# A change to a kernel

A Trainium2 kernel in raw Bass. Each change is traced through the code before it is run; then its result is given, and at the end why.

## The inputs

From the reference program:

~~~python
kernel_name = 'mk_conv_seq_d4_conv_nchw256_r4_36d872'
~~~

The reference program's inputs, by name, type and shape:

~~~text
x: float32 [4, 64, 16, 16]
L0_conv_Wq: float32 [32, 64]
L0_conv_bq: float32 [32]
L0_conv_Wk: float32 [32, 64]
L0_conv_bk: float32 [32]
L0_conv_Wv: float32 [64, 64]
L0_conv_bv: float32 [64]
L1_conv_Wf: float32 [8, 64]
L1_conv_bf: float32 [8]
L1_conv_Wg: float32 [8, 64]
L1_conv_bg: float32 [8]
L1_conv_Wh: float32 [64, 64]
L1_conv_bh: float32 [64]
L1_conv_gamma: float32 [1]
L2_conv_Wq: float32 [64, 64]
L2_conv_Wk: float32 [64, 64]
L2_conv_Wv: float32 [64, 64]
L2_conv_gamma: float32 [1]
L3_conv_gn_w: float32 [64]
L3_conv_gn_b: float32 [64]
L3_conv_qkv_w: float32 [192, 64]
L3_conv_qkv_b: float32 [192]
L3_conv_proj_w: float32 [64, 64]
L3_conv_proj_b: float32 [64]
L3_conv_gproj_w: float32 [64, 64]
L3_conv_gproj_b: float32 [64]
~~~

## The kernel

This version passes the check below.

~~~python
from contextlib import ExitStack
import numpy as np
import concourse.bass as bass
from concourse import mybir
B, C, N = 4, 64, 256
PAIRS = 2
P = 128
HALF = N // 2
HID0 = 32
HID1 = 8
HEADS, HD = 8, 8
GROUP = 2
KINDS1 = 4
KINDS3 = 3
Q_LOW = (2, 3)
K_LOW = (1, 3)
QUAD = 32
MAXROW = KINDS3 * HD
HPG = P // QUAD
EPS = 1e-5
VALUES0 = 4
GROUPS = [
    [("w0", P), ("cols", 16)],
    [("ident", P), ("w1", P), ("wv1", P), ("vb1", P)],
    [("nq2", P), ("nk2", P), ("wv2", P), ("fold", C), ("gavg", P)],
    [("wq3", P), ("wk3", P), ("wv3", P), ("vb3", P), ("wg3", P), ("wp3", P)],
    [("wv0", P), ("vb0", P)],
]
COLS = ["b0", "b1", "low1", "gamma1", "gamma2", "bq3", "bk3", "ones_rows",
        "gn_w", "gn_b", "proj_b", "gproj_b", "minus_ones_rows"]
def places():
    at, where, spans = 0, {}, []
    for group in GROUPS:
        first = at
        for name, width in group:
            where[name] = (at, width)
            at += width
        spans.append((first, at))
    return where, spans, at
def conv_attention_chain(nc: bass.Bass, x: bass.AP, pack: bass.AP, out: bass.AP):
    f32, f32r = mybir.dt.float32, mybir.dt.float32r
    ALU, ACT, AX = mybir.AluOpType, mybir.ActivationFunctionType, mybir.AxisListType
    where, spans, width = places()
    x_pairs = x.rearrange("(p b) c h w -> p (b c) (h w)", p=PAIRS)
    out_pairs = out.rearrange("(p b) c h w -> p (b c) (h w)", p=PAIRS)
    R = range(PAIRS)
    UNITS = 4 * PAIRS
    with ExitStack() as ctx:
        def sb(name, shape, dt=f32):
            return ctx.enter_context(nc.sbuf_tensor(name, shape, dt))
        def pair_sb(name, shape, dt=f32):
            return [sb(f"{name}{p}", shape, dt) for p in R]
        def pair_sem(name):
            return [ctx.enter_context(nc.semaphore(f"{name}{p}")) for p in R]
        W = sb("W", [P, width])
        def w(name):
            a, n = where[name]
            return W[:, a:a + n]
        def col(name):
            a = where["cols"][0] + COLS.index(name)
            return W[:, a:a + 1]
        ident = w("ident")
        ident_r = sb("ident_r", [P, P], f32r)
        idle = sb("idle", [P, N], f32r)
        low_bias1 = sb("low_bias1", [P, 1])
        feature_bias = sb("feature_bias", [P, 2])
        X = pair_sb("X", [P, N])
        Qs = pair_sb("Q", [P, N])
        K0s = pair_sb("K0", [2 * HID0, N])
        A2 = sb("A2", [P, P])
        V = pair_sb("V", [P, 2, P])
        VS = pair_sb("VS", [P, 2, P])
        M1 = pair_sb("M1", [P, N], f32r)
        F1 = pair_sb("F1", [C, N], f32r)
        G1 = pair_sb("G1", [C, N], f32r)
        NM = [[sb(f"NM{p}{b}", [P, 2]) for b in range(2)] for p in R]
        SUM = [[sb(f"SUM{p}{b}", [P, 2]) for b in range(2)] for p in R]
        RS = [[sb(f"RS{p}{b}", [P, 2]) for b in range(2)] for p in R]
        E = [[sb(f"E{p}{b}", [P, 2, N]) for b in range(2)] for p in R]
        ET = [[sb(f"ET{p}{b}", [P, 2, N]) for b in range(2)] for p in R]
        ST6 = pair_sb("ST6", [P, 6])
        MV = pair_sb("MV", [P, 2])
        GM = pair_sb("GM", [P, 8])
        half_pow = sb("half_pow", [P, 1])
        XN = pair_sb("XN", [P, N])
        QH, QL = pair_sb("QH", [P, N], f32r), pair_sb("QL", [P, N], f32r)
        KH, KL = pair_sb("KH", [P, N], f32r), pair_sb("KL", [P, N], f32r)
        sel = {k: sb(f"sel_{k}", [P, HEADS, QUAD], f32r) for k in ("qh", "ql", "kh", "kl")}
        QKS = [sb(f"QKS{i}", [P, 2, N], f32r) for i in range(4)]
        QSA = [sb(f"QSA{i}", [P, N], f32r) for i in range(2)]
        NM3 = [sb(f"NM3{i}", [P, 2, HPG]) for i in range(2)]
        AUGW = [sb(f"AUGW{i}", [P, 2, P], f32r) for i in range(2)]
        E3 = [sb(f"E3{i}", [P, HPG, 2, N]) for i in range(2)]
        VA = pair_sb("VA", [P, 2, 2, HEADS, QUAD])
        OS = [sb(f"OS{i}", [P, 2, N]) for i in range(2)]
        R3 = [sb(f"R3{i}", [P, 4, HPG]) for i in range(2)]
        ON = pair_sb("ON", [P, 2, 2, C])
        OT = pair_sb("OT", [P, N])
        Y = pair_sb("Y", [P, N])
        PS = [ctx.enter_context(nc.psum_tensor(f"PS{p}", [P, 2048], f32)) for p in R]
        bank_a = [PS[p][:, 0:512] for p in R]
        bank_b = [PS[p][:, 512:1024] for p in R]
        bank_c = [PS[p][:, 1024:1536] for p in R]
        bank_d = [PS[p][:, 1536:2048] for p in R]
        s_low, s_high = PS[0][:, 0:1024], PS[1][:, 1024:2048]
        t_banks, mix_bank, turn_bank = PS[1][:, 0:1024], bank_c[0], bank_a[0]
        stack_bank = bank_d[0]
        t_late = PS[1][:, 1024:2048]
        turn_late, back_late, spare_late = bank_b[1], bank_c[1], bank_d[1]
        x_loaded = pair_sem("x_loaded")
        w_loaded = [ctx.enter_context(nc.semaphore(f"w_loaded{g}")) for g in range(len(GROUPS))]
        prep_vector = ctx.enter_context(nc.semaphore("prep_vector"))
        idle_set = ctx.enter_context(nc.semaphore("idle_set"))
        prep_pool = ctx.enter_context(nc.semaphore("prep_pool"))
        q_made, k_made, v_made = pair_sem("q_made"), pair_sem("k_made"), pair_sem("v_made")
        q_out, k_out, v_out = pair_sem("q_out"), pair_sem("k_out"), pair_sem("v_out")
        a2_made = ctx.enter_context(nc.semaphore("a2_made"))
        a2_out = ctx.enter_context(nc.semaphore("a2_out"))
        high_out = pair_sem("high_out")
        scores = pair_sem("scores")
        maxima = pair_sem("maxima")
        exps = pair_sem("exps")
        recips = pair_sem("recips")
        divided = pair_sem("divided")
        turned = pair_sem("turned")
        turned_out = pair_sem("turned_out")
        turned_out1 = pair_sem("turned_out1")
        mixed = pair_sem("mixed")
        x_new = pair_sem("x_new")
        stat = pair_sem("stat")
        group_mean, rstd, xn_out, gfeat_made = (pair_sem(n) for n in
                                                ("group_mean", "rstd", "xn_out", "gfeat_made"))
        q_high, q_low, k_high, k_low = (pair_sem(n) for n in ("q_high", "q_low", "k_high", "k_low"))
        stacked, stack_out, scores3, maxima3, max_high, max_parts = (
            ctx.enter_context(nc.semaphore(n)) for n in
            ("stacked", "stack_out", "scores3", "maxima3", "max_high", "max_parts"))
        aug_made, aug_out, scores_t, exps3, mixed3 = (
            ctx.enter_context(nc.semaphore(n)) for n in
            ("aug_made", "aug_out", "scores_t", "exps3", "mixed3"))
        o_out, o_out_v, turned3, recips3, on_out = (
            ctx.enter_context(nc.semaphore(n))
            for n in ("o_out", "o_out_v", "turned3", "recips3", "on_out"))
        back_made, ot_out, proj_made = (
            ctx.enter_context(nc.semaphore(n)) for n in ("back_made", "ot_out", "proj_made"))
        y_out, stored = pair_sem("y_out"), pair_sem("stored")
        def rows_of_maxima(u):
            return AUGW[u % 2][:, :, :].rearrange("q h (j r) -> q h j r", r=QUAD)
        def t_of(u, two):
            return t_late if two == 1 and u >= 6 else t_banks
        def mix_of(u):
            if u == 6:
                return bank_b[0][:, 0:N]
            if u == 7:
                return bank_a[1][:, 0:N]
            return mix_bank[:, u % 2 * N:(u % 2 + 1) * N]
        def score_banks(u, two):
            return s_low if two == 0 or u == 0 else s_high
        block = ctx.enter_context(nc.Block())
        @block.sync
        def _(sp):
            for p in R:
                sp.dma_start(X[p][:, :], x_pairs[p]).then_inc(x_loaded[p], 16)
            for g, (a, z) in enumerate(spans):
                if g not in (0, VALUES0):
                    sp.dma_start(W[:, a:z], pack[:, a:z]).then_inc(w_loaded[g], 16)
            for p in R:
                sp.wait_ge(y_out[p], 1)
                sp.dma_start(out_pairs[p], Y[p][:, :]).then_inc(stored[p], 16)
            for p in R:
                sp.wait_ge(stored[p], 16)
        ZEROED = 2 * PAIRS + len(sel) + 1
        PREPARED = ZEROED + PAIRS + 1 + 2 * KINDS3
        @block.gpsimd
        def _(pool):
            for p in R:
                pool.memset(AUGW[p][:, :, :].bitcast(f32), 0.0).then_inc(prep_pool, 1)
                pool.memset(VA[p][:, :, :, :, :], 0.0).then_inc(prep_pool, 1)
            for k in sel:
                pool.memset(sel[k][:, :, :].bitcast(f32), 0.0).then_inc(prep_pool, 1)
            pool.memset(half_pow[:, :], -0.5).then_inc(prep_pool, 1)
            pool.wait_ge(prep_pool, ZEROED)
            for p in R:
                pool.memset(VA[p].rearrange("t h b e r -> t (h b e) r")[:, :, HD:HD + 1], 1.0)\
                    .then_inc(prep_pool, 1)
            pool.wait_ge(w_loaded[1], 16)
            pool.wait_ge(w_loaded[2], 16)
            pool.tensor_copy(ident_r[:, :], ident).then_inc(prep_pool, 1)
            fold = w("fold").rearrange("p (h d) -> p h d", d=HD)
            for side, low in (("q", Q_LOW), ("k", K_LOW)):
                for kind in range(KINDS3):
                    part = side + ("l" if kind in low else "h")
                    pool.tensor_copy(sel[part][:, :, kind * HD:(kind + 1) * HD], fold)\
                        .then_inc(prep_pool, 1)
            def group_rstd(p):
                pool.wait_ge(stat[p], 5)
                pool.tensor_tensor(GM[p][:, 3:4], GM[p][:, 2:3], half_pow[:, :], ALU.pow)\
                    .then_inc(rstd[p], 1)
            def parts_of_maxima(u):
                rows, maxima_u = rows_of_maxima(u), NM3[u % 2][:, :, :]
                pool.wait_ge(maxima3, 2 * u + 2)
                if u >= 2:
                    pool.wait_ge(aug_made, u - 1)
                pool.tensor_copy(rows[:, :, :, MAXROW], maxima_u).then_inc(max_high, 1)
                pool.wait_ge(max_high, u + 1)
                pool.tensor_tensor(rows[:, :, :, MAXROW + 1], maxima_u,
                                   rows[:, :, :, MAXROW].bitcast(f32), ALU.subtract)\
                    .then_inc(max_parts, 1)
            group_rstd(0)
            group_rstd(1)
            for u in range(UNITS):
                parts_of_maxima(u)
        @block.tensor
        def _(pe):
            def keep_clock(n, bank):
                for _ in range(n):
                    pe.matmul(bank[:, 0:N], idle[:, 0:P], idle[:, :], start=True, stop=True)
            def halves(t, rows, half):
                return t[rows, half * HALF:(half + 1) * HALF]
            def values(layer, tokens, p):
                if layer == 0:
                    pe.wait_ge(w_loaded[VALUES0], 16)
                for half in range(2):
                    mm = pe.matmul(bank_c[p][:, half * P:(half + 1) * P],
                                   tokens[:, half * HALF:(half + 1) * HALF], w(f"wv{layer}"),
                                   start=True, stop=True)
                mm.then_inc(v_made[p], 1)
            def project(layer, p):
                if layer == 0:
                    pe.wait_ge(x_loaded[p], 16)
                    if p == 0:
                        pe.wait_ge(w_loaded[0], 16)
                else:
                    if p == 0:
                        pe.wait_ge(w_loaded[layer], 16)
                    pe.wait_ge(x_new[p], layer)
                if layer == 2 and p == 0:
                    pe.wait_ge(a2_out, 1)
                lhs = A2[:, :] if layer == 2 else w(f"w{layer}")
                pe.matmul(bank_a[p][:, 0:N], lhs, X[p][:, :], start=True, stop=True)\
                    .then_inc(q_made[p], 1)
            def query_key_product():
                pe.wait_ge(w_loaded[2], 16)
                pe.matmul(bank_d[1][:, N:N + P], w("nq2"), w("nk2"), start=True, stop=True)\
                    .then_inc(a2_made, 1)
            def score(layer, p):
                pe.wait_ge(q_out[p], layer + 1)
                if layer < 2:
                    pe.wait_ge(k_out[p], layer + 1)
                lhs = (Qs, F1, Qs)[layer][p]
                rhs = (K0s, G1, X)[layer][p]
                size = C if layer == 2 else QUAD
                for half in range(2):
                    for b in range(2):
                        rows = slice(b * size, (b + 1) * size)
                        bank = (bank_a, bank_b)[b][p]
                        mm = pe.matmul(bank[:, half * N:(half + 1) * N], halves(lhs, rows, half),
                                       rhs[rows, :], start=True, stop=True)
                        if half == 1:
                            mm.then_inc(scores[p], 1)
            def turn(layer, b, p):
                bank = (bank_a, bank_b)[b][p]
                pe.wait_ge(divided[p], 2 * layer + b + 1)
                if layer == 0 and p == 0 and b == 0:
                    pe.wait_ge(w_loaded[1], 16)
                for m in range(2):
                    for n in range(2):
                        tp = pe.transpose(bank[:, m * N + n * HALF:m * N + (n + 1) * HALF],
                                          E[p][b][:, n, m * HALF:(m + 1) * HALF], ident)
                tp.then_inc(turned[p], 1)
            def mix(layer, p):
                pe.wait_ge(v_out[p], layer + 1)
                if layer == 1:
                    pe.wait_ge(divided[p], 4)
                else:
                    pe.wait_ge(turned_out[p], layer // 2 + 1)
                    pe.wait_ge(turned_out1[p], layer // 2 + 1)
                lhs, rhs = (VS[p], E[p]) if layer == 1 else (V[p], ET[p])
                for m in range(2):
                    for b in range(2):
                        mm = pe.matmul(bank_c[p][b * C:(b + 1) * C, 0:N],
                                       lhs[:, m, b * C:(b + 1) * C], rhs[b][:, m, :],
                                       start=(m == 0), stop=(m == 1))
                mm.then_inc(mixed[p], 1)
            def group_means(p):
                pe.wait_ge(stat[p], 2)
                pe.matmul(bank_d[p][:, 0:2], w("gavg"), MV[p][:, :], start=True, stop=True)\
                    .then_inc(group_mean[p], 1)
            def project3(p):
                if p == 0:
                    pe.wait_ge(w_loaded[3], 16)
                pe.wait_ge(stat[p], 8)
                pe.matmul(bank_d[p][:, 0:1], w("wg3"), GM[p][:, 6:7], start=True, stop=True)\
                    .then_inc(gfeat_made[p], 1)
                pe.wait_ge(xn_out[p], 1)
                pe.matmul(bank_b[p][:, 0:N], w("wk3"), XN[p][:, :], start=True, stop=True)\
                    .then_inc(k_made[p], 1)
                pe.matmul(bank_a[p][:, 0:N], w("wq3"), XN[p][:, :], start=True, stop=True)\
                    .then_inc(q_made[p], 1)
            def stack(u):
                p, b, g = u // 4, u // 2 % 2, u % 2
                rows = slice(b * C, (b + 1) * C)
                if u == 0:
                    pe.wait_ge(prep_pool, PREPARED)
                elif u < 3:
                    pe.wait_ge(stack_out, u)
                else:
                    pe.wait_ge(aug_out, u - 2)
                for i, side, hi, lo, high, low in ((1, "k", KH, KL, k_high, k_low),
                                                   (0, "q", QH, QL, q_high, q_low)):
                    if u % 4 == 0:
                        pe.wait_ge(high[p], 1)
                        pe.wait_ge(low[p], 1)
                    for part, t in (("h", hi), ("l", lo)):
                        lhs = sel[side + part][rows, g * HPG:(g + 1) * HPG, :]
                        mm = pe.matmul(stack_bank[:, i * N:(i + 1) * N],
                                       lhs.rearrange("c h r -> c (h r)"), t[p][rows, :],
                                       start=(part == "h"), stop=(part == "l"))
                mm.then_inc(stacked, 1)
            def score3(u, two):
                pe.wait_ge(stack_out, u + 1)
                if u == 1 and two == 1:
                    pe.wait_ge(v_out[1], 4)
                    pe.wait_ge(stat[1], 10)
                elif u == 0 and two == 1 or u == 1:
                    pe.wait_ge(maxima3, u + 1)
                elif u > 1:
                    pe.wait_ge(maxima3, 2 * u - 1 + two)
                if two == 0 and u in (6, 7):
                    pe.wait_ge(on_out, 1)
                bank = score_banks(u, two)
                for half in range(2):
                    for j in (2 * two, 2 * two + 1):
                        rows = slice(j * QUAD, j * QUAD + MAXROW)
                        at = (j % 2) * 2 * N + half * N
                        mm = pe.matmul(bank[:, at:at + N],
                                       QKS[u % 4][rows, 0, half * HALF:(half + 1) * HALF],
                                       QKS[u % 4][rows, 1, :], start=True, stop=True)
                mm.then_inc(scores3, 1)
            def max_rows(u):
                pe.wait_ge(max_parts, u + 1)
                if u + 2 < UNITS:
                    pe.wait_ge(stack_out, u + 3)
                else:
                    pe.wait_ge(aug_out, u)
                for half in range(2):
                    mm = pe.matmul(stack_bank[:, half * HALF:(half + 1) * HALF],
                                   AUGW[u % 2][:, half, :], ident_r[:, :], start=True, stop=True)
                mm.then_inc(aug_made, 1)
            def score_t(u, two):
                pe.wait_ge(aug_out, u + 1)
                if u == 0 and two == 0:
                    pe.wait_ge(k_low[1], 1)
                    pe.wait_ge(q_low[1], 1)
                elif u == 6 and two == 1:
                    pe.wait_ge(maxima3, 2 * UNITS)
                elif u == 7:
                    pe.wait_ge(exps3, 13 + two)
                else:
                    pe.wait_ge(exps3, 2 * u + two)
                for m in range(2):
                    for j in (2 * two, 2 * two + 1):
                        rows = slice(j * QUAD, (j + 1) * QUAD)
                        at = (j % 2) * 2 * N + m * N
                        mm = pe.matmul(t_of(u, two)[:, at:at + N],
                                       QKS[u % 4][rows, 1, m * HALF:(m + 1) * HALF],
                                       QSA[u % 2][rows, :], start=True, stop=True)
                mm.then_inc(scores_t, 1)
            def mix3(u):
                p, b, g = u // 4, u // 2 % 2, u % 2
                pe.wait_ge(exps3, 2 * u + 2)
                pe.wait_ge(v_out[p], 4)
                if u in (2, 4):
                    pe.wait_ge(o_out, u // 2)
                if u == 6:
                    pe.wait_ge(maxima3, 2 * UNITS - 1)
                for m in range(2):
                    for j in range(HPG):
                        mm = pe.matmul(mix_of(u)[j * QUAD:(j + 1) * QUAD, :],
                                       VA[p][:, m, b, g * HPG + j, :], E3[u % 2][:, j, m, :],
                                       start=(m == 0), stop=(m == 1))
                mm.then_inc(mixed3, 1)
            def turn3(batch, groups, n):
                if n in (3, 4):
                    pe.wait_ge(o_out_v, n - 2)
                else:
                    pe.wait_ge(o_out, (1, 2, 3)[n // 2])
                if n in (2, 3, 5):
                    pe.wait_ge(on_out, n - 1)
                if batch < 2:
                    pe.wait_ge(maxima3, 4 * batch + 11)
                if n == 4:
                    pe.wait_ge(exps3, 15)
                bank = turn_late if batch == 3 else turn_bank
                for g in groups:
                    for half in range(2):
                        at = (2 * g + half) * P
                        tp = pe.transpose(bank[:, at:at + P],
                                          OS[batch % 2][:, g, half * HALF:(half + 1) * HALF], ident)
                tp.then_inc(turned3, 1)
            def back3(p):
                pe.wait_ge(on_out, (2, 5)[p])
                pe.wait_ge(aug_out, UNITS)
                bank = (stack_bank, back_late)[p]
                if p == 1:
                    pe.wait_ge(exps3, 2 * UNITS)
                for half in range(2):
                    tp = pe.transpose(bank[:, half * HALF:(half + 1) * HALF],
                                      ON[p][:, half, :, :].rearrange("q b c -> q (b c)"), ident)
                tp.then_inc(back_made, 1)
            def out3(p):
                pe.wait_ge(ot_out, p + 1)
                bank = (stack_bank, back_late)[p]
                pe.matmul(bank[:, 0:N], w("wp3"), OT[p][:, :], start=True, stop=True)\
                    .then_inc(proj_made, 1)
            pe.wait_ge(idle_set, 1)
            keep_clock(9, bank_d[0])
            project(0, 0)
            keep_clock(3, bank_d[0])
            values(0, X[0], 0)
            score(0, 0)
            keep_clock(2, bank_d[0])
            project(0, 1)
            keep_clock(12, bank_d[0])
            turn(0, 0, 0)
            values(0, X[1], 1)
            turn(0, 1, 0)
            score(0, 1)
            query_key_product()
            mix(0, 0)
            keep_clock(4, bank_d[0])
            project(1, 0)
            values(1, X[0], 0)
            turn(0, 0, 1)
            turn(0, 1, 1)
            keep_clock(4, bank_d[0])
            score(1, 0)
            mix(0, 1)
            keep_clock(4, bank_d[0])
            project(1, 1)
            keep_clock(4, bank_d[0])
            values(1, X[1], 1)
            mix(1, 0)
            score(1, 1)
            keep_clock(6, bank_d[0])
            project(2, 0)
            values(2, X[0], 0)
            score(2, 0)
            mix(1, 1)
            keep_clock(5, bank_d[0])
            project(2, 1)
            turn(2, 0, 0)
            values(2, X[1], 1)
            turn(2, 1, 0)
            score(2, 1)
            mix(2, 0)
            keep_clock(9, bank_d[1])
            group_means(0)
            keep_clock(9, bank_d[1])
            turn(2, 0, 1)
            turn(2, 1, 1)
            project3(0)
            values(3, XN[0], 0)
            stack(0)
            mix(2, 1)
            score3(0, 0)
            keep_clock(6, bank_d[1])
            stack(1)
            group_means(1)
            pe.wait_ge(v_out[0], 4)
            keep_clock(5, mix_bank)
            score3(0, 1)
            stack(2)
            keep_clock(4, mix_bank)
            project3(1)
            values(3, XN[1], 1)
            keep_clock(2, mix_bank)
            score3(1, 0)
            max_rows(0)
            keep_clock(4, mix_bank)
            score_t(0, 0)
            score3(1, 1)
            stack(3)
            keep_clock(4, mix_bank)
            score_t(0, 1)
            score3(2, 0)
            keep_clock(5, mix_bank)
            score3(2, 1)
            max_rows(1)
            keep_clock(6, mix_bank)
            score_t(1, 0)
            score3(3, 0)
            stack(4)
            keep_clock(4, mix_bank)
            score_t(1, 1)
            score3(3, 1)
            max_rows(2)
            mix3(0)
            score_t(2, 0)
            score3(4, 0)
            stack(5)
            score_t(2, 1)
            score3(4, 1)
            max_rows(3)
            mix3(1)
            score_t(3, 0)
            score3(5, 0)
            stack(6)
            score_t(3, 1)
            score3(5, 1)
            max_rows(4)
            mix3(2)
            turn3(0, (0, 1), 1)
            score_t(4, 0)
            score3(6, 0)
            stack(7)
            score_t(4, 1)
            score3(6, 1)
            max_rows(5)
            mix3(3)
            score_t(5, 0)
            score3(7, 0)
            score_t(5, 1)
            score3(7, 1)
            max_rows(6)
            mix3(4)
            score_t(6, 0)
            score_t(6, 1)
            max_rows(7)
            mix3(5)
            score_t(7, 0)
            turn3(1, (0, 1), 2)
            score_t(7, 1)
            mix3(6)
            back3(0)
            turn3(2, (0, 1), 3)
            turn3(3, (0,), 4)
            mix3(7)
            out3(0)
            pe.wait_ge(exps3, 2 * UNITS)
            keep_clock(2, spare_late)
            turn3(3, (1,), 5)
            keep_clock(3, spare_late)
            back3(1)
            keep_clock(3, spare_late)
            out3(1)
        @block.scalar
        def _(act):
            def queries(layer, p):
                if layer == 0 and p == 0:
                    act.wait_ge(prep_vector, 1)
                act.wait_ge(q_made[p], layer + 1)
                if layer == 1:
                    act.activation(M1[p][:, :], bank_a[p][:, 0:N], ACT.Identity,
                                   bias=low_bias1[:, :], scale=col("low1")).then_inc(high_out[p], 1)
                    return
                if layer == 0:
                    rows = slice(0, 2 * HID0)
                    act.activation(Qs[p][rows, :], bank_a[p][rows, 0:N], ACT.Identity,
                                   bias=col("b0")[rows, :]).then_inc(q_out[p], 1)
                else:
                    act.activation(Qs[p][:, :], bank_a[p][:, 0:N], ACT.Copy).then_inc(q_out[p], 1)
            def product_out():
                act.wait_ge(a2_made, 1)
                act.activation(A2[:, :], bank_d[1][:, N:N + P], ACT.Copy).then_inc(a2_out, 1)
            def values2(p):
                act.wait_ge(v_made[p], 3)
                act.activation(V[p][:, :, :].rearrange("t h c -> t (h c)"), bank_c[p][:, 0:N],
                               ACT.Copy).then_inc(v_out[p], 1)
            def exponents(layer, b, p):
                bank = (bank_a, bank_b)[b][p]
                act.wait_ge(maxima[p], 2 * layer + b + 1)
                for half in range(2):
                    e = act.activation(E[p][b][:, half, :], bank[:, half * N:(half + 1) * N],
                                       ACT.Exp, bias=NM[p][b][:, half:half + 1],
                                       accum_out=SUM[p][b][:, half:half + 1])
                e.then_inc(exps[p], 1)
            def turned_copy(layer, p):
                act.wait_ge(turned[p], 2 * (layer // 2) + 1)
                act.activation(ET[p][0][:, :, :].rearrange("m h n -> m (h n)"), bank_a[p][:, :],
                               ACT.Copy).then_inc(turned_out[p], 1)
            def high_parts(p):
                act.wait_ge(k_made[p], 1)
                act.wait_ge(stat[p], 9)
                act.activation(KH[p][:, :], bank_b[p][:, 0:N], ACT.Identity, bias=GM[p][:, 2:3])\
                    .then_inc(k_high[p], 1)
                act.wait_ge(q_made[p], 4)
                act.activation(QH[p][:, :], bank_a[p][:, 0:N], ACT.Identity, bias=col("bq3"))\
                    .then_inc(q_high[p], 1)
            def stack_copy(u):
                act.wait_ge(stacked, u + 1)
                if u >= 4:
                    act.wait_ge(scores_t, 2 * u - 6)
                act.activation(QKS[u % 4][:, :, :].rearrange("r i n -> r (i n)"), stack_bank[:, :],
                               ACT.Identity, bias=col("ones_rows")).then_inc(stack_out, 1)
            def exps_t(u, two):
                act.wait_ge(scores_t, 2 * u + two + 1)
                if u >= 2:
                    act.wait_ge(mixed3, u - 1)
                act.activation(
                    E3[u % 2][:, 2 * two:2 * two + 2, :, :].rearrange("k j m q -> k (j m q)"),
                    t_of(u, two)[:, :], ACT.Exp, scale=float(HD) ** -0.5).then_inc(exps3, 1)
            def o_copy(batch):
                act.wait_ge(mixed3, 2 * batch + 2)
                if batch == 3:
                    act.wait_ge(turned3, 2)
                    act.activation(OS[1][:, 1, :], mix_of(7), ACT.Copy).then_inc(o_out, 1)
                else:
                    act.activation(OS[batch][:, :, :].rearrange("r g q -> r (g q)"), mix_bank[:, :],
                                   ACT.Copy).then_inc(o_out, 1)
            def ot_copy(p):
                act.wait_ge(back_made, p + 1)
                act.activation(OT[p][:, :], (stack_bank, back_late)[p][:, 0:N], ACT.Copy)\
                    .then_inc(ot_out, 1)
            for g in (0, VALUES0):
                a, z = spans[g]
                act.dma_start(W[:, a:z], pack[:, a:z]).then_inc(w_loaded[g], 16)
            act.preload_act_table(ACT.Exp)
            queries(0, 0)
            exponents(0, 0, 0)
            queries(0, 1)
            exponents(0, 1, 0)
            turned_copy(0, 0)
            exponents(0, 0, 1)
            product_out()
            exponents(0, 1, 1)
            queries(1, 0)
            turned_copy(0, 1)
            exponents(1, 0, 0)
            exponents(1, 1, 0)
            queries(1, 1)
            exponents(1, 0, 1)
            queries(2, 0)
            exponents(1, 1, 1)
            exponents(2, 0, 0)
            values2(0)
            exponents(2, 1, 0)
            queries(2, 1)
            values2(1)
            turned_copy(2, 0)
            exponents(2, 0, 1)
            exponents(2, 1, 1)
            turned_copy(2, 1)
            high_parts(0)
            stack_copy(0)
            stack_copy(1)
            stack_copy(2)
            high_parts(1)
            exps_t(0, 0)
            stack_copy(3)
            exps_t(0, 1)
            exps_t(1, 0)
            stack_copy(4)
            exps_t(1, 1)
            exps_t(2, 0)
            stack_copy(5)
            exps_t(2, 1)
            exps_t(3, 0)
            stack_copy(6)
            o_copy(0)
            exps_t(3, 1)
            exps_t(4, 0)
            stack_copy(7)
            exps_t(4, 1)
            exps_t(5, 0)
            o_copy(1)
            exps_t(5, 1)
            exps_t(6, 0)
            exps_t(6, 1)
            exps_t(7, 0)
            exps_t(7, 1)
            ot_copy(0)
            o_copy(3)
            ot_copy(1)
        @block.vector
        def _(dve):
            dve.memset(idle[:, :].bitcast(f32), 0.0).then_inc(idle_set, 1)
            dve.wait_ge(w_loaded[0], 16)
            dve.tensor_tensor(low_bias1[:, :], col("b1"), col("low1"), ALU.mult)\
                .then_inc(prep_vector, 1)
            for i, name in enumerate(("bk3", "proj_b")):
                dve.scalar_tensor_tensor(feature_bias[:, i:i + 1], col("gproj_b"), 0.1, col(name),
                                         ALU.mult, ALU.add).then_inc(prep_vector, 1)
            def keys(layer, p):
                if layer == 1:
                    dve.wait_ge(high_out[p], 1)
                    for dst, rows, done in ((F1, slice(0, C), q_out), (G1, slice(C, P), k_out)):
                        dve.scalar_tensor_tensor(dst[p][:, :], bank_a[p][rows, 0:N],
                                                 col("b1")[rows, :], M1[p][rows, :].bitcast(f32),
                                                 ALU.add, ALU.subtract).then_inc(done[p], 1)
                    return
                rows = slice(2 * HID0, 4 * HID0)
                dve.wait_ge(q_made[p], 1)
                dve.tensor_scalar(K0s[p][:, :], bank_a[p][rows, 0:N], col("b0")[rows, :], None,
                                  ALU.add).then_inc(k_out[p], 1)
            def add_value_bias(layer, p):
                if layer == 0 and p == 0:
                    dve.wait_ge(w_loaded[VALUES0], 16)
                dve.wait_ge(v_made[p], layer + 1)
                bias = w(f"vb{layer}").unsqueeze(1).broadcast_to([P, 2, P])
                dve.tensor_tensor(V[p][:, :, :], bank_c[p][:, 0:N].rearrange(
                    "t (h c) -> t h c", h=2), bias, ALU.add).then_inc(v_out[p], 1)
            def row_maxima(layer, b, p):
                bank = (bank_a, bank_b)[b][p]
                dve.wait_ge(scores[p], 2 * layer + b + 1)
                dve.tensor_reduce(NM[p][b][:, :], bank.rearrange("r (h c) -> r h c", h=2), AX.X,
                                  ALU.max, negate=True).then_inc(maxima[p], 1)
            def divide(layer, b, p):
                i = 2 * layer + b
                dve.wait_ge(exps[p], i + 1)
                dve.reciprocal(RS[p][b][:, :], SUM[p][b][:, :]).then_inc(recips[p], 1)
                dve.wait_ge(recips[p], i + 1)
                if layer == 1:
                    cols = slice(b * C, (b + 1) * C)
                    dve.wait_ge(v_out[p], 2)
                    dve.tensor_tensor(VS[p][:, :, cols], V[p][:, :, cols],
                                      RS[p][b][:, :].unsqueeze(2).broadcast_to([P, 2, C]),
                                      ALU.mult).then_inc(divided[p], 1)
                else:
                    for half in range(2):
                        d = dve.tensor_scalar(E[p][b][:, half, :], E[p][b][:, half, :],
                                              RS[p][b][:, half:half + 1], None, ALU.mult)
                    d.then_inc(divided[p], 1)
            def turned_copy(layer, p):
                dve.wait_ge(turned[p], 2 * (layer // 2) + 2)
                dve.tensor_copy(ET[p][1][:, :, :].rearrange("m h n -> m (h n)"), bank_b[p][:, :])\
                    .then_inc(turned_out1[p], 1)
            def residual(layer, p):
                dve.wait_ge(mixed[p], layer + 1)
                if layer == 0:
                    dve.tensor_tensor(X[p][:, :], bank_c[p][:, 0:N], X[p][:, :], ALU.add)\
                        .then_inc(x_new[p], 1)
                else:
                    dve.scalar_tensor_tensor(X[p][:, :], bank_c[p][:, 0:N], col(f"gamma{layer}"),
                                             X[p][:, :], ALU.mult, ALU.add).then_inc(x_new[p], 1)
            def small(p, n, ins):
                ins.then_inc(stat[p], 1)
                dve.wait_ge(stat[p], n)
            def statistics(p):
                dve.wait_ge(x_new[p], 3)
                small(p, 1, dve.bn_stats(ST6[p][:, :], X[p][:, :]))
                small(p, 2, dve.bn_aggr(MV[p][:, :], ST6[p][:, :]))
            def group_variance(p):
                m = GM[p]
                dve.wait_ge(group_mean[p], 1)
                dve.tensor_tensor(m[:, 0:1], MV[p][:, 0:1], bank_d[p][:, 0:1], ALU.subtract)\
                    .then_inc(stat[p], 1)
                small(p, 4, dve.tensor_scalar(m[:, 7:8], bank_d[p][:, 1:2], EPS, None, ALU.add))
                small(p, 5, dve.scalar_tensor_tensor(m[:, 2:3], m[:, 0:1], m[:, 0:1], m[:, 7:8],
                                                     ALU.mult, ALU.add))
            def normalise(p):
                m = GM[p]
                dve.wait_ge(rstd[p], 1)
                small(p, 6, dve.tensor_tensor(m[:, 4:5], m[:, 3:4], col("gn_w"), ALU.mult))
                small(p, 7, dve.scalar_tensor_tensor(m[:, 5:6], bank_d[p][:, 0:1], m[:, 4:5],
                                                     col("gn_b"), ALU.mult, ALU.subtract))
                dve.scalar_tensor_tensor(m[:, 6:7], MV[p][:, 0:1], m[:, 4:5], m[:, 5:6],
                                         ALU.mult, ALU.subtract).then_inc(stat[p], 1)
                dve.tensor_scalar(XN[p][:, :], X[p][:, :], m[:, 4:5], m[:, 5:6], ALU.mult,
                                  ALU.subtract).then_inc(xn_out[p], 1)
            def global_feature(p):
                m = GM[p]
                dve.wait_ge(gfeat_made[p], 1)
                if p == 0:
                    dve.wait_ge(prep_vector, 3)
                for column, i in ((2, 0), (1, 1)):
                    dve.scalar_tensor_tensor(m[:, column:column + 1], bank_d[p][:, 0:1], 0.1,
                                             feature_bias[:, i:i + 1], ALU.mult, ALU.add)\
                        .then_inc(stat[p], 1)
            def low_queries(p):
                dve.wait_ge(q_high[p], 1)
                dve.scalar_tensor_tensor(QL[p][:, :], bank_a[p][:, 0:N], col("bq3"),
                                         QH[p][:, :].bitcast(f32), ALU.add, ALU.subtract)\
                    .then_inc(q_low[p], 1)
            def low_keys(p):
                dve.wait_ge(k_high[p], 1)
                dve.scalar_tensor_tensor(KL[p][:, :], bank_b[p][:, 0:N], GM[p][:, 2:3],
                                         KH[p][:, :].bitcast(f32), ALU.add, ALU.subtract)\
                    .then_inc(k_low[p], 1)
            def values3(p):
                dve.wait_ge(v_made[p], 4)
                if p == 0:
                    dve.wait_ge(prep_pool, PREPARED)
                src = bank_c[p][:, 0:N].rearrange("t (x e d) -> t x e d", e=HEADS, d=HD)
                bias = w("vb3")[:, 0:C].rearrange("t (e d) -> t e d", d=HD)
                dve.tensor_tensor(
                    VA[p].rearrange("t h b e r -> t (h b) e r")[:, :, :, 0:HD], src,
                    bias.unsqueeze(1).broadcast_to([P, 4, HEADS, HD]), ALU.add)\
                    .then_inc(v_out[p], 1)
            def maxima_of(u, two):
                dve.wait_ge(scores3, 2 * u + two + 1)
                if u >= 2:
                    dve.wait_ge(max_parts, u - 1)
                to = NM3[u % 2][:, :, 2 * two:2 * two + 2].rearrange("q h j -> q j h")
                dve.tensor_reduce(to, score_banks(u, two).rearrange("q (j h k) -> q j h k", j=2, h=2),
                                  AX.X, ALU.max, negate=True).then_inc(maxima3, 1)
            def add_max_rows(u):
                dve.wait_ge(aug_made, u + 1)
                if u >= 2:
                    dve.wait_ge(scores_t, 2 * u - 2)
                dve.scalar_tensor_tensor(QSA[u % 2][:, :], stack_bank[:, 0:N], col("minus_ones_rows"),
                                         QKS[u % 4][:, 0, :].bitcast(f32), ALU.add, ALU.add)\
                    .then_inc(aug_out, 1)
            def o_copy2():
                dve.wait_ge(mixed3, 6)
                dve.wait_ge(turned3, 1)
                dve.tensor_copy(OS[0][:, :, :].rearrange("r g q -> r (g q)"), mix_bank[:, :])\
                    .then_inc(o_out_v, 1)
            def o_copy3():
                dve.wait_ge(mixed3, 7)
                dve.wait_ge(turned3, 2)
                dve.tensor_copy(OS[1][:, 0, :], mix_of(6)).then_inc(o_out_v, 1)
            def divide3(batch, groups, n):
                p, b = divmod(batch, 2)
                dve.wait_ge(turned3, n)
                for_groups = slice(2 * groups[0], 2 * groups[-1] + 2)
                bank = turn_late if batch == 3 else turn_bank
                src = bank.rearrange("q (x j r) -> q x j r", x=4, r=QUAD)[:, for_groups]
                dve.reciprocal(R3[batch % 2][:, for_groups, :], src[:, :, :, HD]).then_inc(recips3, 1)
                dve.wait_ge(recips3, n)
                for g in groups:
                    to = ON[p][:, :, b, g * HPG * HD:(g + 1) * HPG * HD]
                    rows = slice(2 * (g - groups[0]), 2 * (g - groups[0]) + 2)
                    d = dve.tensor_tensor(
                        to.rearrange("q h (j d) -> q h j d", d=HD), src[:, rows, :, 0:HD],
                        R3[batch % 2][:, 2 * g:2 * g + 2, :].unsqueeze(3)
                        .broadcast_to([P, 2, HPG, HD]), ALU.mult)
                d.then_inc(on_out, 1)
            def result(p):
                dve.wait_ge(proj_made, p + 1)
                dve.scalar_tensor_tensor(Y[p][:, :], (stack_bank, back_late)[p][:, 0:N],
                                         GM[p][:, 1:2], X[p][:, :], ALU.add, ALU.add)\
                    .then_inc(y_out[p], 1)
            keys(0, 0)
            add_value_bias(0, 0)
            row_maxima(0, 0, 0)
            row_maxima(0, 1, 0)
            divide(0, 0, 0)
            keys(0, 1)
            divide(0, 1, 0)
            add_value_bias(0, 1)
            turned_copy(0, 0)
            row_maxima(0, 0, 1)
            row_maxima(0, 1, 1)
            residual(0, 0)
            divide(0, 0, 1)
            divide(0, 1, 1)
            add_value_bias(1, 0)
            keys(1, 0)
            turned_copy(0, 1)
            row_maxima(1, 0, 0)
            row_maxima(1, 1, 0)
            residual(0, 1)
            divide(1, 0, 0)
            divide(1, 1, 0)
            keys(1, 1)
            add_value_bias(1, 1)
            residual(1, 0)
            row_maxima(1, 0, 1)
            row_maxima(1, 1, 1)
            divide(1, 0, 1)
            divide(1, 1, 1)
            row_maxima(2, 0, 0)
            row_maxima(2, 1, 0)
            residual(1, 1)
            divide(2, 0, 0)
            divide(2, 1, 0)
            turned_copy(2, 0)
            row_maxima(2, 0, 1)
            row_maxima(2, 1, 1)
            residual(2, 0)
            statistics(0)
            divide(2, 0, 1)
            group_variance(0)
            divide(2, 1, 1)
            normalise(0)
            global_feature(0)
            turned_copy(2, 1)
            low_keys(0)
            low_queries(0)
            residual(2, 1)
            statistics(1)
            values3(0)
            maxima_of(0, 0)
            group_variance(1)
            normalise(1)
            global_feature(1)
            maxima_of(0, 1)
            low_keys(1)
            low_queries(1)
            add_max_rows(0)
            values3(1)
            maxima_of(1, 0)
            maxima_of(1, 1)
            maxima_of(2, 0)
            add_max_rows(1)
            maxima_of(2, 1)
            maxima_of(3, 0)
            add_max_rows(2)
            maxima_of(3, 1)
            maxima_of(4, 0)
            add_max_rows(3)
            maxima_of(4, 1)
            maxima_of(5, 0)
            add_max_rows(4)
            divide3(0, (0, 1), 1)
            maxima_of(5, 1)
            maxima_of(6, 0)
            add_max_rows(5)
            maxima_of(6, 1)
            maxima_of(7, 0)
            add_max_rows(6)
            maxima_of(7, 1)
            add_max_rows(7)
            o_copy2()
            divide3(1, (0, 1), 2)
            o_copy3()
            divide3(2, (0, 1), 3)
            divide3(3, (0,), 4)
            divide3(3, (1,), 5)
            result(0)
            result(1)
def packed(i):
    where, _, width = places()
    pack = np.zeros((P, width), np.float32)
    def put(name, t):
        a, n = where[name]
        pack[:t.shape[0], a:a + t.shape[1]] = t
    def both(name, wt):
        a, _ = where[name]
        for b in range(2):
            pack[b * C:(b + 1) * C, a + b * C:a + b * C + wt.shape[1]] = wt
    def column(name, v):
        pack[:, where["cols"][0] + COLS.index(name)] = v
    for side, name in enumerate(("L0_conv_Wq", "L0_conv_Wk")):
        for b in range(2):
            at = where["w0"][0] + (2 * side + b) * HID0
            pack[b * C:(b + 1) * C, at:at + HID0] = i[name].T
    both("wv0", i["L0_conv_Wv"].T)
    both("wv1", i["L1_conv_Wh"].T)
    both("nq2", i["L2_conv_Wq"])
    both("nk2", i["L2_conv_Wk"])
    both("wv2", i["L2_conv_Wv"].T)
    qkv, qkv_b = i["L3_conv_qkv_w"], i["L3_conv_qkv_b"]
    both("wq3", qkv[0:C].T)
    both("wk3", qkv[C:2 * C].T)
    both("wv3", qkv[2 * C:3 * C].T)
    both("wg3", i["L3_conv_gproj_w"].T)
    both("wp3", i["L3_conv_proj_w"].T)
    a, _ = where["w1"]
    for side, name in enumerate(("L1_conv_Wf", "L1_conv_Wg")):
        for b in range(2):
            at = a + side * C + b * KINDS1 * HID1
            pack[b * C:(b + 1) * C, at:at + KINDS1 * HID1] = np.tile(i[name].T, (1, KINDS1))
    for name, v in (("vb0", i["L0_conv_bv"]), ("vb1", i["L1_conv_bh"]), ("vb3", qkv_b[2 * C:])):
        put(name, np.tile(v, (P, 2)))
    column("b0", np.concatenate([np.tile(i["L0_conv_bq"], 2), np.tile(i["L0_conv_bk"], 2)]))
    column("b1", np.concatenate([np.tile(i["L1_conv_bf"], 2 * KINDS1),
                                 np.tile(i["L1_conv_bg"], 2 * KINDS1)]))
    column("gamma1", i["L1_conv_gamma"][0])
    column("gamma2", i["L2_conv_gamma"][0])
    column("bq3", np.tile(qkv_b[0:C], 2))
    column("bk3", np.tile(qkv_b[C:2 * C], 2))
    for name, v in (("gn_w", i["L3_conv_gn_w"]), ("gn_b", i["L3_conv_gn_b"]),
                    ("proj_b", i["L3_conv_proj_b"]), ("gproj_b", i["L3_conv_gproj_b"])):
        column(name, np.tile(v, 2))
    rows = np.arange(P)
    column("low1", np.concatenate([np.isin(rows[:C] // HID1 % KINDS1, Q_LOW),
                                   np.isin(rows[:C] // HID1 % KINDS1, K_LOW)]))
    ones = (rows % QUAD == MAXROW) | (rows % QUAD == MAXROW + 1)
    column("ones_rows", ones)
    column("minus_ones_rows", -1.0 * ones)
    put("ident", np.eye(P))
    put("fold", np.eye(C)[rows % C])
    put("gavg", (rows[:, None] // GROUP == rows[None, :] // GROUP) / GROUP)
    return pack
def kernel(**inputs):
    import concourse.bacc as bacc
    from concourse.bass_utils import run_bass_kernel_spmd
    inputs = {k: np.asarray(v) for k, v in inputs.items()}
    arrays = {"x": np.ascontiguousarray(inputs["x"]), "pack": packed(inputs)}
    nc = bacc.Bacc("TRN2", target_bir_lowering=False, num_devices=1)
    args = [nc.dram_tensor(n, a.shape, mybir.dt.from_np(a.dtype), kind="ExternalInput").ap()
            for n, a in arrays.items()]
    args.append(nc.dram_tensor("out", (B, C, 16, 16), mybir.dt.float32, kind="ExternalOutput").ap())
    conv_attention_chain(nc, *args)
    return run_bass_kernel_spmd(nc, [arrays], core_ids=[0]).results[0]["out"]
~~~

## The check

Each version is built for the chip and then run in the instruction-level simulator with its race detector on. The run must end, and the outputs must be finite and agree with the reference within bounds. A version can fail by a data race, a semaphore race, a deadlock, NaN or inf, wrong values, a read of memory that it has not written, or a refusal by the build. The simulator fills memory that was never written with NaN and refuses most reads of bytes that still belong to an earlier tile.

## Change 1, to the kernel above

~~~diff
--- before.py
+++ after.py
@@ -22,7 +22,7 @@
 GROUPS = [
     [("w0", P), ("cols", 16)],
     [("ident", P), ("w1", P), ("wv1", P), ("vb1", P)],
-    [("nq2", P), ("nk2", P), ("wv2", P), ("fold", C), ("gavg", P)],
+    [("nq2", P), ("nk2", P), ("wv2", P), ("fold", 2 * C), ("gavg", P)],
     [("wq3", P), ("wk3", P), ("wv3", P), ("vb3", P), ("wg3", P), ("wp3", P)],
     [("wv0", P), ("vb0", P)],
 ]
@@ -85,7 +85,7 @@
         XN = pair_sb("XN", [P, N])
         QH, QL = pair_sb("QH", [P, N], f32r), pair_sb("QL", [P, N], f32r)
         KH, KL = pair_sb("KH", [P, N], f32r), pair_sb("KL", [P, N], f32r)
-        sel = {k: sb(f"sel_{k}", [P, HEADS, QUAD], f32r) for k in ("qh", "ql", "kh", "kl")}
+        sel = {k: sb(f"sel_{k}", [P, 2, HEADS, QUAD], f32r) for k in ("qh", "ql", "kh", "kl")}
         QKS = [sb(f"QKS{i}", [P, 2, N], f32r) for i in range(4)]
         QSA = [sb(f"QSA{i}", [P, N], f32r) for i in range(2)]
         NM3 = [sb(f"NM3{i}", [P, 2, HPG]) for i in range(2)]
@@ -176,7 +176,7 @@
                 pool.memset(AUGW[p][:, :, :].bitcast(f32), 0.0).then_inc(prep_pool, 1)
                 pool.memset(VA[p][:, :, :, :, :], 0.0).then_inc(prep_pool, 1)
             for k in sel:
-                pool.memset(sel[k][:, :, :].bitcast(f32), 0.0).then_inc(prep_pool, 1)
+                pool.memset(sel[k][:, :, :, :].bitcast(f32), 0.0).then_inc(prep_pool, 1)
             pool.memset(half_pow[:, :], -0.5).then_inc(prep_pool, 1)
             pool.wait_ge(prep_pool, ZEROED)
             for p in R:
@@ -185,11 +185,11 @@
             pool.wait_ge(w_loaded[1], 16)
             pool.wait_ge(w_loaded[2], 16)
             pool.tensor_copy(ident_r[:, :], ident).then_inc(prep_pool, 1)
-            fold = w("fold").rearrange("p (h d) -> p h d", d=HD)
+            fold = w("fold").rearrange("p (b h d) -> p b h d", b=2, d=HD)
             for side, low in (("q", Q_LOW), ("k", K_LOW)):
                 for kind in range(KINDS3):
                     part = side + ("l" if kind in low else "h")
-                    pool.tensor_copy(sel[part][:, :, kind * HD:(kind + 1) * HD], fold)\
+                    pool.tensor_copy(sel[part][:, :, :, kind * HD:(kind + 1) * HD], fold)\
                         .then_inc(prep_pool, 1)
             def group_rstd(p):
                 pool.wait_ge(stat[p], 5)
@@ -298,22 +298,23 @@
                     .then_inc(q_made[p], 1)
             def stack(u):
                 p, b, g = u // 4, u // 2 % 2, u % 2
-                rows = slice(b * C, (b + 1) * C)
                 if u == 0:
                     pe.wait_ge(prep_pool, PREPARED)
                 elif u < 3:
                     pe.wait_ge(stack_out, u)
                 else:
                     pe.wait_ge(aug_out, u - 2)
+                    if u > 3:
+                        keep_clock(2, stack_bank)
                 for i, side, hi, lo, high, low in ((1, "k", KH, KL, k_high, k_low),
                                                    (0, "q", QH, QL, q_high, q_low)):
                     if u % 4 == 0:
                         pe.wait_ge(high[p], 1)
                         pe.wait_ge(low[p], 1)
                     for part, t in (("h", hi), ("l", lo)):
-                        lhs = sel[side + part][rows, g * HPG:(g + 1) * HPG, :]
+                        lhs = sel[side + part][:, b, g * HPG:(g + 1) * HPG, :]
                         mm = pe.matmul(stack_bank[:, i * N:(i + 1) * N],
-                                       lhs.rearrange("c h r -> c (h r)"), t[p][rows, :],
+                                       lhs.rearrange("c h r -> c (h r)"), t[p][:, :],
                                        start=(part == "h"), stop=(part == "l"))
                 mm.then_inc(stacked, 1)
             def score3(u, two):
@@ -488,42 +489,44 @@
             max_rows(1)
             keep_clock(6, mix_bank)
             score_t(1, 0)
+            stack(4)
             score3(3, 0)
-            stack(4)
             keep_clock(4, mix_bank)
             score_t(1, 1)
             score3(3, 1)
             max_rows(2)
             mix3(0)
             score_t(2, 0)
+            stack(5)
             score3(4, 0)
-            stack(5)
             score_t(2, 1)
             score3(4, 1)
             max_rows(3)
             mix3(1)
             score_t(3, 0)
+            stack(6)
             score3(5, 0)
-            stack(6)
             score_t(3, 1)
             score3(5, 1)
             max_rows(4)
             mix3(2)
             turn3(0, (0, 1), 1)
             score_t(4, 0)
+            stack(7)
             score3(6, 0)
-            stack(7)
             score_t(4, 1)
             score3(6, 1)
             max_rows(5)
             mix3(3)
             score_t(5, 0)
+            keep_clock(6, stack_bank)
             score3(7, 0)
             score_t(5, 1)
             score3(7, 1)
             max_rows(6)
             mix3(4)
             score_t(6, 0)
+            keep_clock(5, stack_bank)
             score_t(6, 1)
             max_rows(7)
             mix3(5)
@@ -970,7 +973,7 @@
     column("ones_rows", ones)
     column("minus_ones_rows", -1.0 * ones)
     put("ident", np.eye(P))
-    put("fold", np.eye(C)[rows % C])
+    put("fold", np.eye(P))
     put("gavg", (rows[:, None] // GROUP == rows[None, :] // GROUP) / GROUP)
     return pack
 def kernel(**inputs):
~~~

### Trace

1. Hunks in order.
- `GROUPS`: `fold` grows from 64 to 128 columns; later offsets in `W` and `pack` shift by 64.
- `sel`: shape `[P, 2, HEADS, QUAD]`, f32r.
- Pool memset of `sel`: four-dim view, `prep_pool`.
- Pool copies of `fold` into `sel` with a batch dim.
- `stack(u)`: operands span 128 partitions; `keep_clock(2, stack_bank)` for u > 3, after the `aug_out` wait.
- PE order: `stack(4..7)` move ahead of `score3(3..6, 0)`; `keep_clock(6, stack_bank)` after `score_t(5, 0)`; `keep_clock(5, stack_bank)` after `score_t(6, 0)`.
- `packed`: `fold` becomes `np.eye(P)`.

2. Layout and counts. `places()` serves both host and kernel, so the offsets move together. `put` writes a 128×128 block into a slot of width `2 * C` = 128. SBUF grows by 256 B for `W` and 4 × 1024 B for `sel` per partition. Pool increments: 2·2 + 4 + 1 = 9 = `ZEROED`; then 2 + 1 + 6, so 18 = `PREPARED`. The instruction count is unchanged, so `stack(0)` still waits for all copies.

3. Are the new operands written and legal? The memset covers all of `sel` and `pool.wait_ge(prep_pool, ZEROED)` precedes the copies. The memset view is contiguous. The copy's output is `[128, 2, 8, 8]` with steps 256, 32, 1, three free dims, within the ISA's 4-D layout that the Trainium skill's page "SBUF — State Buffer" describes; steps stay inside the row of 512. `fold` arrives under `w_loaded[2]`, which Pool waits for. The stationary operand `sel[...][:, b, g*4:(g+1)*4, :]` merges `(h r)` with strides 32 and 1 into 128 contiguous columns: K = 128, M = 128, N = 256, output in one bank, start partition 0 for both operands.

4. Values. `sel[part][c, b, h, kind*8+d]` = 1 exactly when c = 64b + 8h + d. Before: row c in 64b..64b+63 had a 1 where c % 64 = 8h + d. The same selection results; the other batch's rows are multiplied by 0. Could those rows hold NaN? `KH`, `QH`, `KL`, `QL` are written on `[:, :]`, all 128 partitions, by `high_parts`, `low_keys`, `low_queries`, and `stack` waits on `high[p]`, `low[p]` at u = 0 and 4. Both halves were read before as u ran over b, so they are finite, and the zeros add nothing.

5. `keep_clock(2, stack_bank)` in `stack(u)`, u = 4..7, writes `stack_bank[:, 0:N]`. Readers of that bank before `back3(0)`: `stack_copy` (ACT), `add_max_rows` (DVE), and for pair 0 `group_variance`, `normalise`, `global_feature`. For u = 4 the wait is `aug_out >= 2`: `add_max_rows(1)` done, and it follows the pair-0 readers in DVE's queue with a completion increment. `stack_copy(3)`: `max_rows(1)` waited `stack_out >= 4` earlier on PE. For u = 7: `aug_out >= 5`, and `max_rows(4)` waited `stack_out >= 7`. `max_rows(5)` is not yet issued. So no reader is open. The Trainium skill's page "TensorE: Matmul & The Clock Gate" states that matmuls start and end in program order, so the following `start=True` matmuls overwrite the zeros. The k group (start, stop) ends before the q group clears the bits, as before. `idle` is set under `idle_set`.

6. Does moving `stack(u)` before `score3(u-1, 0)` close a cycle? `stack(4)` needs `aug_out >= 2`, `k_high[1]` etc. `score_t(1, 0)`, just ahead, already waits `aug_out >= 2`, and `score_t(0, 0)` waited `k_low[1]`, `q_low[1]`, which follow the highs. Likewise `score_t(2,0)`, `(3,0)`, `(4,0)` wait `aug_out >= 3, 4, 5` ahead of `stack(5)`, `(6)`, `(7)`. So the moved block never blocks. What did it gain from `score3(u-1, 0)`'s waits? `stack_out >= u`, held already by `max_rows(u-3)` (`u + 3`), and `maxima3`, which guards score banks that `stack` does not touch. For `score3(6, 0)` also `on_out >= 1`, guarding `turn_bank`; that wait stays with `score3`. `stack_copy(u)` still waits `stacked >= u+1` and `scores_t >= 2u-6` before overwriting `QKS[u % 4]`. `score3(u-4, ·)` precedes `score_t(u-4, 1)` on PE, so its reads are done too. `stacked` increments keep the order 1..8.

7. `keep_clock(6, stack_bank)` after `score_t(5, 0)`. The last users: `stack(7)` then `stack_copy(7)`, `max_rows(5)` then `add_max_rows(5)`. `max_rows(5)`: u + 2 = 7 < 8, so `pe.wait_ge(stack_out, 8)`; `stack_copy(7)` is complete. `score_t(5, 0)` opens with `pe.wait_ge(aug_out, u + 1)` = 6; `add_max_rows(5)` is complete. The next writer `max_rows(6)` comes later on PE and overwrites columns 0:256 with `start=True`, and `add_max_rows(6)` waits `aug_made >= 7`. The zeros are never read.

8. `keep_clock(5, stack_bank)` after `score_t(6, 0)`. Is `add_max_rows(6)` still reading `max_rows(6)`'s output? `score_t(6, 0)` waits `aug_out >= 7`, the increment of `add_max_rows(6)`. No `stack_copy` remains. `max_rows(7)` follows, overwrites both halves, and increments `aug_made` to 8 on its last matmul, after which `add_max_rows(7)` reads. `back3(0)` uses the bank only after `aug_out >= 8`.

9. Bank neighbours. `stack_bank` is `PS[0][:, 1536:2048]`, a bank of its own; `mix_bank` is 1024:1536 and is read by `o_copy` concurrently, a different bank. Row tiles: the new matmuls use all 128 rows and follow `score_t` matmuls on 32-row tiles, which write `PS[1]` banks, so no shared bank. Inside `stack` every matmul now uses the full array, which removes any row-tile mixing in `stack_bank`. `score3(3, 0)` now follows `stack(4)` and writes `s_low`, columns 0:1024, also disjoint. `keep_clock` increments no semaphore, so no count shifts.

10. Weighing. The counts match, the selection is the same with exact zeros for the other batch, the reorder adds no blocking wait, and each new write to `stack_bank` sits behind a PE wait on the completion of its last readers. The riskiest new access is `keep_clock(6, stack_bank)` after `score_t(5, 0)`, closed by `pe.wait_ge(aug_out, u + 1)` in `score_t` and `pe.wait_ge(stack_out, u + 3)` in `max_rows(5)`. A small residue remains in the build accepting the four-dim Pool copy and in SBUF growth of about 4.3 KiB. The version should pass.

Verdict before the run: it passes the check (chance of passing: 90 in 100).

### Result

The version passed the check.

## Why change 1 passed

A near version failed with a data race:

~~~text
RaceCondition: Serialization hazard (Pool instruction with Q7 core 4 reading SBUF partitions 64-79 then Pool instruction with Q7 core 0 reading SBUF partitions 64-79): the earlier instruction is Pool instruction #16 and engine Pool is only synchronized with Pool instructions through #13 when the current instruction issues; two Q7 cores both reading, or both writing, the same 16 SBUF partitions at the same time can corrupt data and hang the Pool engine (seen on trn2 hardware). Make the Pool engine wait for the earlier instruction's completion before it issues the current one.
Earlier instruction:
[cut]
~~~

From that version to this one:

~~~diff
--- before.py
+++ after.py
@@ -23,5 +23,5 @@
     [("w0", P), ("cols", 16)],
     [("ident", P), ("w1", P), ("wv1", P), ("vb1", P)],
-    [("nq2", P), ("nk2", P), ("wv2", P), ("fold", C), ("gavg", P)],
+    [("nq2", P), ("nk2", P), ("wv2", P), ("fold", 2 * C), ("gavg", P)],
     [("wq3", P), ("wk3", P), ("wv3", P), ("vb3", P), ("wg3", P), ("wp3", P)],
     [("wv0", P), ("vb0", P)],
@@ -170,5 +170,5 @@
                 sp.wait_ge(stored[p], 16)
         ZEROED = 2 * PAIRS + len(sel) + 1
-        PREPARED = ZEROED + PAIRS + 1 + 4 * KINDS3
+        PREPARED = ZEROED + PAIRS + 1 + 2 * KINDS3
         @block.gpsimd
         def _(pool):
@@ -186,12 +186,10 @@
             pool.wait_ge(w_loaded[2], 16)
             pool.tensor_copy(ident_r[:, :], ident).then_inc(prep_pool, 1)
-            fold = w("fold").rearrange("p (h d) -> p h d", d=HD)
+            fold = w("fold").rearrange("p (b h d) -> p b h d", b=2, d=HD)
             for side, low in (("q", Q_LOW), ("k", K_LOW)):
                 for kind in range(KINDS3):
                     part = side + ("l" if kind in low else "h")
-                    for b in range(2):
-                        rows = slice(b * C, (b + 1) * C)
-                        pool.tensor_copy(sel[part][rows, b, :, kind * HD:(kind + 1) * HD],
-                                         fold[rows, :, :]).then_inc(prep_pool, 1)
+                    pool.tensor_copy(sel[part][:, :, :, kind * HD:(kind + 1) * HD], fold)\
+                        .then_inc(prep_pool, 1)
             def group_rstd(p):
                 pool.wait_ge(stat[p], 5)
@@ -976,5 +974,5 @@
     column("minus_ones_rows", -1.0 * ones)
     put("ident", np.eye(P))
-    put("fold", np.eye(C)[rows % C])
+    put("fold", np.eye(P))
     put("gavg", (rows[:, None] // GROUP == rows[None, :] // GROUP) / GROUP)
     return pack
~~~

The place most easily broken is the Pool fill of `sel`. This version fills both batch slots with one copy per kind, `pool.tensor_copy(sel[part][:, :, :, kind * HD:(kind + 1) * HD], fold)`, on all 128 partitions from partition 0. That is possible because `fold` is now `np.eye(P)`, `2 * C` wide, viewed as `"p (b h d) -> p b h d"`.

The rule comes from the message: two Q7 cores must not read the same 16 SBUF partitions in Pool instructions with no wait between them. Cores are counted from the operand's start partition.

The near version split each copy into `for b in range(2)`, reading `fold[rows, :, :]`. Its b = 1 copy starts at partition 64, so core 0 reads partitions 64-79. Core 4 reads them in `pool.tensor_copy(ident_r[:, :], ident)`, the only full-partition Pool read ahead of the split copies (the memsets read nothing), and no wait follows that copy. The passing kernel has the same copy with no wait; there the copies after it span `[:, ...]` from partition 0, so each core keeps its own 16 partitions. The same holds here.

The new `keep_clock` writes to `stack_bank` sit behind `pe.wait_ge(aug_out, u + 1)`, `pe.wait_ge(aug_out, u - 2)` and `pe.wait_ge(stack_out, u + 3)`. On the chip: not run.

The trace in hindsight. Steps 5, 7 and 8 decided the forecast for the `stack_bank` writes. Step 3 checked the Pool copy for shape and writers but never asked which Q7 core reads which partitions, the point on which the near version failed; the version is safe there only because the copies span all partitions from 0. The run settles the two doubts left in step 10: the build accepts the four-dim Pool copy, and the SBUF growth (256 + 4 × 1024 = 4352 B per partition) fits.

To carry over. When a change reshapes or splits GpSimd instructions that follow one another with no wait, note each operand's start partition and check that no two Q7 cores read, or write, the same 16 partitions. A split at partition 64 after a full-partition instruction needs a wait on the earlier instruction's completion.
